# A change to a kernel

A Trainium2 kernel in Tile for eight cores. Each change is traced through the code before it is run; then its result is given, and at the end why.

## The inputs

From the reference program:

~~~python
kernel_name = 'mk_adj_preln_d1_adj_r2_ff9b28'
_drawn_inputs = setup_float32
def setup_float32(seed: int=0):
    np.random.seed(seed)
    _w = jnp.asarray
    def _rec_inputs():
        import jax
        import jax.numpy as jnp
        _gk = jax.random.key(0)
        x = -0.0005963 + 1.001 * jax.random.normal(jax.random.fold_in(_gk, 1), (2048, 256), jnp.float32)
        _w = (1.0 + jnp.arange(2048, dtype=jnp.float32)) ** (-0.5)
        _w = _w / _w.mean()
        _pij = jnp.clip(0.0078125 * _w[:, None] * _w[None, :], 0.0, 1.0)
        _a = jax.random.uniform(jax.random.fold_in(_gk, 2), (2048, 2048)) < _pij
        _af = _a.astype(jnp.float32)
        adj = _af
        return (x, adj)
    x, adj = _rec_inputs()
    def _L0_gnn_setup():
        import jax, jax.numpy as jnp
        import numpy as np
        N = 3072
        D_IN = 256
        D_OUT = 256
        DENSITY = 0.005
        key = jax.random.key(0)
        ks = jax.random.split(key, 12)
        x = jax.random.normal(ks[0], (N, D_IN), dtype=jnp.float32)
        adj_a = (jax.random.uniform(ks[1], (N, N)) < DENSITY).astype(jnp.float32)
        adj_b = (jax.random.uniform(ks[2], (N, N)) < DENSITY).astype(jnp.float32)
        W_sa = jax.random.normal(ks[3], (D_IN, D_OUT), dtype=jnp.float32) * (1.414 / np.sqrt(D_IN + D_OUT))
        a_sa = jax.random.normal(ks[4], (1, 2 * D_OUT), dtype=jnp.float32) * (1.414 / np.sqrt(1 + 2 * D_OUT))
        stdv = 1.0 / np.sqrt(D_OUT)
        W_gcnb = jax.random.uniform(ks[5], (D_IN, D_OUT), minval=-stdv, maxval=stdv, dtype=jnp.float32)
        b_gcnb = jax.random.uniform(ks[6], (D_OUT,), minval=-stdv, maxval=stdv, dtype=jnp.float32)
        s = 1.0 / np.sqrt(2 * D_IN)
        Wa = jax.random.uniform(ks[7], (1, 2 * D_IN), minval=-s, maxval=s, dtype=jnp.float32)
        ba = jax.random.uniform(ks[8], (1,), minval=-s, maxval=s, dtype=jnp.float32)
        Wb = jax.random.uniform(ks[9], (1, 2 * D_IN), minval=-s, maxval=s, dtype=jnp.float32)
        bb = jax.random.uniform(ks[10], (1,), minval=-s, maxval=s, dtype=jnp.float32)
        return {'x': x, 'adj_a': adj_a, 'adj_b': adj_b, 'W_sa': W_sa, 'a_sa': a_sa, 'W_gcnb': W_gcnb, 'b_gcnb': b_gcnb, 'Wa': Wa, 'ba': ba, 'Wb': Wb, 'bb': bb}
    _L0_gnn_all = _L0_gnn_setup()
    _L0_gnn_in = {k: v for k, v in _L0_gnn_all.items() if k in ('W_sa', 'a_sa', 'W_gcnb', 'b_gcnb', 'Wa', 'ba', 'Wb', 'bb')}
    del _L0_gnn_all
    return {'x': x, 'adj': adj, 'L0_gnn_W_sa': _L0_gnn_in['W_sa'], 'L0_gnn_a_sa': _L0_gnn_in['a_sa'], 'L0_gnn_W_gcnb': _L0_gnn_in['W_gcnb'], 'L0_gnn_b_gcnb': _L0_gnn_in['b_gcnb'], 'L0_gnn_Wa': _L0_gnn_in['Wa'], 'L0_gnn_ba': _L0_gnn_in['ba'], 'L0_gnn_Wb': _L0_gnn_in['Wb'], 'L0_gnn_bb': _L0_gnn_in['bb']}
def setup_float32(seed=0):
    import zlib
    import numpy as np
    out = dict(_drawn_inputs(seed))
    spreads = {}
    factors = {'L0_gnn_W_sa': 2.942, 'L0_gnn_a_sa': 8.0, 'L0_gnn_b_gcnb': 23.426, 'L0_gnn_Wa': 4.262}
    for name, (base, spread) in spreads.items():
        noise = np.random.default_rng([zlib.crc32(name.encode()), seed]).standard_normal(out[name].shape)
        drawn = base * np.exp(spread * noise) if base else spread * noise
        out[name] = jnp.asarray(drawn.astype(out[name].dtype))
    for name, factor in factors.items():
        out[name] = (out[name] * factor).astype(out[name].dtype)
    return out
def setup_inputs():
    return {k: jnp.asarray(v).astype(jnp.bfloat16) for k, v in setup_float32(0).items()}
~~~

## The kernel

This version passes the check below.

~~~python
from concourse import mybir
from concourse.masks import make_identity
from concourse.libnrt import logical_to_physical_core_id, PhysicalAddress, get_dma_mask_from_physical
F32 = mybir.dt.float32
BF = mybir.dt.bfloat16
F16 = mybir.dt.float16
OP = mybir.AluOpType
ACT = mybir.ActivationFunctionType
C8 = ("core_a", "core_b", "hbm")
def input_shard_spec():
    return {"x": (C8, None), "adj": (C8, None)}
def kernel(tc, ins, outs):
    nc = tc.nc
    x, adj, out = ins["x"], ins["adj"], outs[0]
    W_sa, a_sa, W_g, b_g = ins["L0_gnn_W_sa"], ins["L0_gnn_a_sa"], ins["L0_gnn_W_gcnb"], ins["L0_gnn_b_gcnb"]
    Wa, ba, Wb, bb = ins["L0_gnn_Wa"], ins["L0_gnn_ba"], ins["L0_gnn_Wb"], ins["L0_gnn_bb"]
    D = 256
    ET_ = mybir.EngineType
    with tc.sbuf_pool(name="sb", bufs=1) as p, tc.psum_pool(name="rot", bufs=4) as rp, \
            tc.psum_pool(name="acc", bufs=1) as accp, \
            tc.manual_schedule(engines={ET_.PE, ET_.DVE, ET_.Activation, ET_.Pool, ET_.SP}):
        xs = p.tile([128, 2, D], BF, name="xs")
        arow = p.tile([1, 512], BF, name="arow")
        rows = p.tile([1, 512 * 2 + 256 + 2], BF, name="rows")
        wsa = p.tile([128, 2, D], BF, name="wsa")
        ad = [p.tile([128, 2, 512], BF, name="ad%d" % k) for k in range(4)]
        wg = p.tile([128, 2, D], BF, name="wg")
        av = adj[:, :].rearrange("(t p) j -> p t j", p=128)
        nc.sync.dma_start(out=xs[:], in_=x[:, :].rearrange("(t p) d -> p t d", p=128))
        nc.scalar.dma_start(out=wsa[:], in_=W_sa[:, :].rearrange("(k p) d -> p k d", p=128))
        nc.sync.dma_start(out=arow[:], in_=a_sa[:, :])
        def load_adj(eng, k):
            eng.dma_start(out=ad[k][:], in_=av[:, :, k * 512:(k + 1) * 512])
        load_adj(nc.scalar, 0)
        load_adj(nc.sync, 1)
        nc.sync.dma_start(out=rows[:, 0:512], in_=Wa[:, :])
        nc.sync.dma_start(out=rows[:, 512:1024], in_=Wb[:, :])
        load_adj(nc.sync, 2)
        nc.sync.dma_start(out=rows[:, 1024:1280], in_=b_g[:].unsqueeze(0))
        nc.sync.dma_start(out=rows[:, 1280:1281], in_=ba[:].unsqueeze(0))
        nc.sync.dma_start(out=rows[:, 1281:1282], in_=bb[:].unsqueeze(0))
        epst = p.tile([128, 1], F32, name="epst")
        nc.vector.memset(epst[:], 1e-5)
        sq = p.tile([128, 4], F32, name="sq")
        nc.scalar.activation(sq[:, 2:3], epst[:], ACT.Sqrt)
        ones = p.tile([128, 256], BF, name="ones")
        nc.vector.memset(ones[:], 1.0)
        ident = p.tile([128, 128], BF, name="ident")
        make_identity(nc, ident[:])
        lneps = p.tile([128, 1], F32, name="lneps")
        nc.vector.memset(lneps[:], -11.512925464970229)
        oall = p.tile([128, 2, 8, 256], BF, name="oall")
        hall = [p.tile([128, 8, D], BF, name="hall%d" % t) for t in range(2)]
        wall = [p.tile([128, 8, D + 2], BF, name="wall%d" % t) for t in range(2)]
        srall = p.tile([128, 8, 4], F32, name="srall")
        y = p.tile([128, 2, D], BF, name="y")
        AH = accp.tile([128, 2, 256], F32, name="AH")
        EH = [accp.tile([128, D + 2], F32, name="EH%d" % i) for i in range(2)]
        PB = accp.tile([128, 2, D], F32, name="PB")
        def bank(shape, dt, name):
            return rp.tile(shape, dt, name=name, tag="rot")
        def warm(n):
            for _ in range(n):
                nc.tensor.matmul(PB[:, 0, :], ones[:, 0:128], ones[:], start=True, stop=True)
        st = p.tile([128, 2, 6], F32, name="st")
        mv = p.tile([128, 2, 2], F32, name="mv")
        rstd = p.tile([128, 2], F32, name="rstd")
        g = p.tile([128, 2, D], BF, name="g")
        h = [p.tile([128, D], BF, name="h%d" % t) for t in range(2)]
        nc.vector.bn_stats(st[:, 0, :], xs[:, 0, :])
        nc.vector.bn_aggr(mv[:, 0, :], st[:, 0, :])
        nc.scalar.activation(sq[:, 0:1], mv[:, 0, 1:2], ACT.Sqrt, bias=epst[:])
        nc.vector.bn_stats(st[:, 1, :], xs[:, 1, :])
        nc.vector.tensor_scalar(g[:, 0, :], xs[:, 0, :], mv[:, 0, 0:1], 0.0, op0=OP.subtract, op1=OP.max)
        nc.vector.reciprocal(rstd[:, 0:1], sq[:, 0:1])
        nc.vector.bn_aggr(mv[:, 1, :], st[:, 1, :])
        nc.vector.tensor_scalar_mul(h[0][:], g[:, 0, :], rstd[:, 0:1])
        warm(10)
        pac = bank([128, 2, 2], F32, "pac")
        for ko in range(2):
            for s_ in range(2):
                nc.tensor.matmul(pac[:, ko, s_:s_ + 1], arow[0:1, s_ * 256 + ko * 128:s_ * 256 + (ko + 1) * 128], ones[0:1, 0:1], start=True, stop=True)
        acol = p.tile([128, 2, 2], BF, name="acol")
        nc.scalar.copy(acol[:], pac[:])
        wsaT = p.tile([128, 2, D], BF, name="wsaT")
        pw = bank([128, 2, D], BF, "pw")
        for k in range(2):
            for ko in range(2):
                nc.tensor.transpose(pw[:, ko, k * 128:(k + 1) * 128], wsa[:, k, ko * 128:(ko + 1) * 128], ident[:])
        nc.scalar.activation(sq[:, 1:2], mv[:, 1, 1:2], ACT.Sqrt, bias=epst[:])
        nc.scalar.copy(wsaT[:], pw[:])
        nc.scalar.activation(sq[:, 3:4], sq[:, 2:3], ACT.Exp)
        nc.vector.tensor_scalar(g[:, 1, :], xs[:, 1, :], mv[:, 1, 0:1], 0.0, op0=OP.subtract, op1=OP.max)
        nc.vector.reciprocal(rstd[:, 1:2], sq[:, 1:2])
        nc.vector.tensor_scalar_mul(h[1][:], g[:, 1, :], rstd[:, 1:2])
        hw = [p.tile([128, D + 2], BF, name="hw%d" % t) for t in range(2)]
        for t in range(2):
            nc.gpsimd.memset(hw[t][:, D:D + 2], 1.0)
        adT = p.tile([128, 2, 8, 256], BF, name="adT")
        Q = p.tile([128, 2, 8, 256], BF, name="Q")
        pts = {}
        def adj_t(k):
            pt = bank([128, 2, 2, 256], BF, "pt")
            for r in range(2):
                for t in range(2):
                    for ih in range(2):
                        c = (r * 2 + t) * 128
                        nc.tensor.transpose(pt[:, t, r, ih * 128:(ih + 1) * 128], ad[k][:, ih, c:c + 128], ident[:])
            pts[k] = pt
        def adj_evac(k, on_act):
            sl = adT[:, :, 2 * k:2 * k + 2, :]
            (nc.scalar.copy if on_act else nc.vector.tensor_copy)(sl, pts[k][:])
        def adj_mask(k):
            nc.vector.tensor_scalar(Q[:, :, 2 * k:2 * k + 2, :], adT[:, :, 2 * k:2 * k + 2, :], 0.0, None, op0=OP.not_equal)
        hT = p.tile([128, 2, 256], BF, name="hT")
        ph = bank([128, 2, 256], BF, "ph")
        def h_transpose(t):
            for k in range(2):
                nc.tensor.transpose(ph[:, k, t * 128:(t + 1) * 128], h[t][:, k * 128:(k + 1) * 128], ident[:])
        pwl = bank([128, 2, 2], F32, "pwl")
        warm(2)
        h_transpose(0)
        warm(1)
        h_transpose(1)
        for k in range(2):
            for ko in range(2):
                nc.tensor.matmul(pwl[:, k, :], wsaT[:, ko, k * 128:(k + 1) * 128], acol[:, ko, :], start=(ko == 0), stop=(ko == 1))
        wc = p.tile([128, 2, 2], BF, name="wc")
        nc.vector.tensor_copy(hT[:], ph[:])
        nc.vector.tensor_copy(wc[:], pwl[:])
        adj_t(0)
        prow = bank([128, 2, 2], F32, "prow")
        for t in range(2):
            for k in range(2):
                nc.tensor.matmul(prow[:, t, :], hT[:, k, t * 128:(t + 1) * 128], wc[:, k, :], start=(k == 0), stop=(k == 1))
        wl = p.tile([128, 2, 128], BF, name="wl")
        nc.vector.tensor_copy(wl[:], wc[:, :, 0:1].to_broadcast([128, 2, 128]))
        sr = p.tile([128, 4], F32, name="sr")
        nc.vector.tensor_scalar_mul(sr[:, 0:2], prow[:, :, 1], 100.0 / 99.0)
        nc.vector.tensor_scalar_mul(sr[:, 2:4], prow[:, :, 1], 1.0 / 99.0)
        nc.vector.memset(ad[3][0:1, 0, 0:1], 0.0)
        load_adj(nc.sync, 3)
        psl = bank([128, 256], F32, "psl")
        for k in range(2):
            nc.tensor.matmul(psl[:], wl[:, k, :], hT[:, k, :], start=(k == 0), stop=(k == 1))
        SL = p.tile([128, 256], F16, name="SL")
        nc.vector.tensor_copy(SL[:], psl[:])
        adj_evac(0, True)
        adj_t(1)
        adj_evac(1, True)
        slown = p.tile([128, 2], F32, name="slown")
        nc.scalar.copy(slown[:], prow[:, :, 0])
        pg = bank([128, 8], F32, "pg")
        for n, base in enumerate((0, 512)):
            for q in range(4):
                nc.tensor.matmul(pg[:, n * 4 + q:n * 4 + q + 1], rows[0:1, base + q * 128:base + (q + 1) * 128], ones[0:1, 0:1], start=True, stop=True)
        pgv = pg[:].rearrange("p (n h k) -> p h k n", n=2, h=2)
        wcol = p.tile([128, 2, 2, 2], BF, name="wcol")
        nc.scalar.copy(wcol[:], pgv)
        phw = bank([128, 2, D], F32, "phw")
        for t in range(2):
            for k in range(2):
                nc.tensor.matmul(phw[:, t, :], hT[:, k, t * 128:(t + 1) * 128], wsa[:, k, :], start=(t == 0 and k == 0), stop=(t == 1 and k == 1))
        for t in range(2):
            nc.scalar.copy(hw[t][:, 0:D], phw[:, t, :])
        adj_t(2)
        with tc.collective(replica_groups=[list(range(8))], shared_outs=[srall[:], hall[0][:], hall[1][:], wall[0][:], wall[1][:], oall[:]], sems=7) as cc:
            s = cc.sems
            def gather(dst, src, sem):
                inc = cc.remote_dma_broadcast_einops(dst[:], src[:], remote_sem=sem, repeat="R p f -> S p R f")
                cc.wait_inc(sem, inc, acquire=[dst[:]])
            gather(hall[0], h[0], s[1])
            gather(srall, sr, s[0])
            gather(hall[1], h[1], s[2])
            gather(wall[0], hw[0], s[5])
            gather(wall[1], hw[1], s[6])
            M = p.tile([128, 2, 8, 256], F16, name="M")
            X = p.tile([128, 2, 8, 256], BF, name="X")
            ET = p.tile([128, 2, 8, 256], BF, name="ET")
            def m_part(ts, rs):
                for t in ts:
                    for r in rs:
                        nc.vector.tensor_scalar(M[:, t, r, :], SL[:], srall[:, r, t:t + 1], srall[:, r, 2 + t:3 + t], op0=OP.add, op1=OP.max)
            def sel(a, ts, rs):
                return a[:, ts[0]:ts[-1] + 1, rs[0]:rs[-1] + 1, :]
            def x_part(ts, rs):
                nc.scalar.activation(sel(X, ts, rs), sel(M, ts, rs), ACT.Exp, scale=-0.99)
            def tt_part(eng, ts, rs):
                eng.tensor_tensor(sel(ET, ts, rs), sel(X, ts, rs), sel(Q, ts, rs), op=OP.mult)
            def a_part(t, rs, start=False, stop=False):
                for r in rs:
                    for k in range(2):
                        nc.tensor.matmul(AH[:, k, :], hall[t][:, r, k * 128:(k + 1) * 128], adT[:, t, r, :],
                                         start=(start and r == rs[0] and k == 0), stop=(stop and r == rs[-1] and k == 1))
            def e_part(ih, t, rs, start=False, stop=False):
                for r in rs:
                    nc.tensor.matmul(EH[ih][:], ET[:, t, r, ih * 128:(ih + 1) * 128], wall[t][:, r, :],
                                     start=(start and r == rs[0]), stop=(stop and r == rs[-1]))
            xh = p.tile([128, 2, D], F32, name="xh")
            nc.gpsimd.tensor_scalar_add(xh[:], xs[:], 0.5)
            m_part([0], range(0, 3))
            x_part([0], range(0, 3))
            adj_evac(2, False)
            adj_mask(0)
            m_part([0], range(3, 6))
            x_part([0], range(3, 6))
            adj_mask(1)
            nc.vector.memset(wg[0:1, 0, 0:1], 0.0)
            nc.sync.dma_start(out=wg[:], in_=W_g[:, :].rearrange("(k p) d -> p k d", p=128))
            tt_part(nc.vector, [0], range(0, 3))
            adj_mask(2)
            tt_part(nc.gpsimd, [0], range(3, 6))
            m_part([1], range(0, 3))
            a_part(0, range(0, 6), start=True)
            for ih in range(2):
                nc.tensor.matmul(PB[:, ih, :], ones[0:1, 0:128], rows[:, 1024:1280], start=(ih == 0), stop=False)
            prow2 = bank([128, 2, 2], F32, "prow2")
            for t in range(2):
                nc.tensor.matmul(prow2[:, t, :], ones[0:1, 0:128], rows[0:1, 1280:1282], start=(t == 0), stop=False)
            for t in range(2):
                for k in range(2):
                    nc.tensor.matmul(prow2[:, t, :], hT[:, k, t * 128:(t + 1) * 128], wcol[:, 1, k, :], start=False, stop=(t == 1 and k == 1))
            gown = p.tile([128, 2, 2], F32, name="gown")
            nc.scalar.copy(gown[:], prow2[:])
            eps = p.tile([128, 2], F32, name="eps")
            nc.scalar.activation(eps[:], slown[:], ACT.Exp, scale=0.01, bias=lneps[:])
            a_part(1, range(0, 6))
            adj_t(3)
            adj_evac(3, True)
            x_part([1], range(0, 3))
            m_part([1], range(3, 6))
            x_part([1], range(3, 6))
            tt_part(nc.gpsimd, [1], range(0, 3))
            m_part([0, 1], range(6, 8))
            adj_mask(3)
            tt_part(nc.vector, [1], range(3, 6))
            e_part(0, 0, range(0, 3), start=True)
            e_part(1, 0, range(0, 3), start=True)
            a_part(0, range(6, 8))
            a_part(1, range(6, 8), stop=True)
            AHs = p.tile([128, 2, 256], BF, name="AHs")
            nc.scalar.copy(AHs[:], AH[:])
            x_part([0, 1], range(6, 8))
            tt_part(nc.vector, [0, 1], range(6, 8))
            e_part(0, 0, range(3, 6))
            e_part(1, 0, range(3, 6))
            e_part(0, 1, range(0, 3))
            e_part(1, 1, range(0, 3))
            PG = bank([128, 2, 2], F32, "PG")
            for ih in range(2):
                for k in range(2):
                    nc.tensor.matmul(PG[:, ih, :], AHs[:, k, ih * 128:(ih + 1) * 128], wcol[:, 0, k, :], start=(ih == 0 and k == 0), stop=(ih == 1 and k == 1))
            for ih in range(2):
                for k in range(2):
                    nc.tensor.matmul(PB[:, ih, :], AHs[:, k, ih * 128:(ih + 1) * 128], wg[:, k, :], start=False, stop=(ih == 1 and k == 1))
            e_part(0, 1, range(3, 6))
            e_part(0, 0, range(6, 8))
            e_part(0, 1, range(6, 8), stop=True)
            e_part(1, 1, range(3, 6))
            e_part(1, 0, range(6, 8))
            e_part(1, 1, range(6, 8), stop=True)
            gl = p.tile([128, 2, 2], F32, name="gl")
            gt = p.tile([128, 2, 2], F32, name="gt")
            gate = p.tile([128, 2, 2], F32, name="gate")
            z1 = p.tile([128, 2, D], F32, name="z1")
            nc.vector.tensor_tensor(gl[:], PG[:], gown[:], op=OP.add)
            nc.scalar.activation(gt[:], gl[:], ACT.Tanh, scale=0.5)
            nc.vector.tensor_scalar(gate[:], gt[:], 0.5, 0.5, op0=OP.mult, op1=OP.add)
            for ih in range(2):
                nc.scalar.activation(z1[:, ih, :], PB[:, ih, :], ACT.Copy, scale=gate[:, ih, 1:2])
            den = p.tile([128, 2, 4], F32, name="den")
            z = p.tile([128, 2, D], F32, name="z")
            th = p.tile([128, 2, D], F32, name="th")
            for ih in range(2):
                nc.vector.tensor_tensor(den[:, ih, 0:1], EH[ih][:, D:D + 1], eps[:, ih:ih + 1], op=OP.add)
                nc.vector.reciprocal(den[:, ih, 1:2], den[:, ih, 0:1])
                nc.vector.tensor_tensor(den[:, ih, 2:3], den[:, ih, 1:2], gate[:, ih, 0:1], op=OP.mult)
                nc.vector.scalar_tensor_tensor(z[:, ih, :], EH[ih][:, 0:D], den[:, ih, 2:3], z1[:, ih, :], op0=OP.mult, op1=OP.add)
                nc.scalar.activation(th[:, ih, :], z[:, ih, :], ACT.Tanh, scale=0.5)
                nc.vector.scalar_tensor_tensor(y[:, ih, :], th[:, ih, :], 0.5, xh[:, ih, :], op0=OP.mult, op1=OP.add)
            ov = out[:, :].rearrange("(r t p) d -> p t r d", r=8, t=2)
            for arm in tc.SwitchCoreId([mybir.EngineType.Pool, mybir.EngineType.SP], n=128):
                rank = arm.logical % 8
                pd = logical_to_physical_core_id(arm.logical - rank, arm.node_id_4, trn_type="TRN2")
                dst = PhysicalAddress.from_phys(pd, node_id=arm.node_id_4)
                mask = get_dma_mask_from_physical(arm.pa.phys, pd)
                for ih in range(2):
                    if rank:
                        cc.remote_dma(oall[:, ih, rank], y[:, ih], remote_sem=s[3 + ih], pid=dst.pnc, routing_id=dst.rid, dma_engine_mask=mask)
                if rank == 0:
                    for ih in range(2):
                        tot = sum(bin(get_dma_mask_from_physical(logical_to_physical_core_id(arm.logical + r, arm.node_id_4, trn_type="TRN2"), pd)).count("1") for r in range(1, 8))
                        cc.wait_inc(s[3 + ih], tot, acquire=[oall[:, ih]])
                        nc.sync.dma_start(out=ov[:, ih, 1:8], in_=oall[:, ih, 1:8])
            for ih in range(2):
                nc.scalar.dma_start(out=ov[:, ih, 0], in_=y[:, ih])
~~~

## The check

Each version is built for the chip and then run in the instruction-level simulator with its race detector on. The run must end, and the outputs must be finite and agree with the reference within bounds. A version can fail by a data race, a semaphore race, a deadlock, NaN or inf, wrong values, a read of memory that it has not written, or a refusal by the build. The simulator fills memory that was never written with NaN and refuses most reads of bytes that still belong to an earlier tile. Tile gives a tile its slot at its first write; tiles of one tag take their slots in the order in which the code first writes them, while other ready work may be reordered; a deadlock over slots is found when the kernel is built.

## Change 1, to the kernel above

~~~diff
--- before.py
+++ after.py
@@ -21,24 +21,27 @@
             tc.manual_schedule(engines={ET_.PE, ET_.DVE, ET_.Activation, ET_.Pool, ET_.SP}):
         xs = p.tile([128, 2, D], BF, name="xs")
         arow = p.tile([1, 512], BF, name="arow")
-        rows = p.tile([1, 512 * 2 + 256 + 2], BF, name="rows")
+        rows = p.tile([1, 512 * 2], BF, name="rows")
+        brow = p.tile([1, D + 2], BF, name="brow")
         wsa = p.tile([128, 2, D], BF, name="wsa")
         ad = [p.tile([128, 2, 512], BF, name="ad%d" % k) for k in range(4)]
-        wg = p.tile([128, 2, D], BF, name="wg")
+        wg = p.tile([128, 2, D + 2], BF, name="wg")
         av = adj[:, :].rearrange("(t p) j -> p t j", p=128)
+        def load_adj(eng, k):
+            eng.dma_start(out=ad[k][:], in_=av[:, :, k * 512:(k + 1) * 512])
         nc.sync.dma_start(out=xs[:], in_=x[:, :].rearrange("(t p) d -> p t d", p=128))
         nc.scalar.dma_start(out=wsa[:], in_=W_sa[:, :].rearrange("(k p) d -> p k d", p=128))
         nc.sync.dma_start(out=arow[:], in_=a_sa[:, :])
-        def load_adj(eng, k):
-            eng.dma_start(out=ad[k][:], in_=av[:, :, k * 512:(k + 1) * 512])
         load_adj(nc.scalar, 0)
         load_adj(nc.sync, 1)
+        nc.sync.dma_start(out=wg[:, :, 0:D], in_=W_g[:, :].rearrange("(k p) d -> p k d", p=128))
         nc.sync.dma_start(out=rows[:, 0:512], in_=Wa[:, :])
         nc.sync.dma_start(out=rows[:, 512:1024], in_=Wb[:, :])
         load_adj(nc.sync, 2)
-        nc.sync.dma_start(out=rows[:, 1024:1280], in_=b_g[:].unsqueeze(0))
-        nc.sync.dma_start(out=rows[:, 1280:1281], in_=ba[:].unsqueeze(0))
-        nc.sync.dma_start(out=rows[:, 1281:1282], in_=bb[:].unsqueeze(0))
+        load_adj(nc.sync, 3)
+        nc.sync.dma_start(out=brow[:, 0:D], in_=b_g[:].unsqueeze(0))
+        nc.sync.dma_start(out=brow[:, D:D + 1], in_=ba[:].unsqueeze(0))
+        nc.sync.dma_start(out=brow[:, D + 1:D + 2], in_=bb[:].unsqueeze(0))
         epst = p.tile([128, 1], F32, name="epst")
         nc.vector.memset(epst[:], 1e-5)
         sq = p.tile([128, 4], F32, name="sq")
@@ -50,18 +53,21 @@
         lneps = p.tile([128, 1], F32, name="lneps")
         nc.vector.memset(lneps[:], -11.512925464970229)
         oall = p.tile([128, 2, 8, 256], BF, name="oall")
-        hall = [p.tile([128, 8, D], BF, name="hall%d" % t) for t in range(2)]
+        gall = [p.tile([128, 8, D + 2], BF, name="gall%d" % t) for t in range(2)]
         wall = [p.tile([128, 8, D + 2], BF, name="wall%d" % t) for t in range(2)]
         srall = p.tile([128, 8, 4], F32, name="srall")
         y = p.tile([128, 2, D], BF, name="y")
-        AH = accp.tile([128, 2, 256], F32, name="AH")
+        gw = [p.tile([128, D + 2], BF, name="gw%d" % t) for t in range(2)]
+        hw = [p.tile([128, D + 2], BF, name="hw%d" % t) for t in range(2)]
+        for t in range(2):
+            nc.gpsimd.memset(hw[t][:, D:D + 2], 1.0)
+        PA = [accp.tile([128, D + 2], F32, name="PA%d" % i) for i in range(2)]
         EH = [accp.tile([128, D + 2], F32, name="EH%d" % i) for i in range(2)]
-        PB = accp.tile([128, 2, D], F32, name="PB")
         def bank(shape, dt, name):
             return rp.tile(shape, dt, name=name, tag="rot")
         def warm(n):
             for _ in range(n):
-                nc.tensor.matmul(PB[:, 0, :], ones[:, 0:128], ones[:], start=True, stop=True)
+                nc.tensor.matmul(PA[0][:, 0:256], ones[:, 0:128], ones[:], start=True, stop=True)
         st = p.tile([128, 2, 6], F32, name="st")
         mv = p.tile([128, 2, 2], F32, name="mv")
         rstd = p.tile([128, 2], F32, name="rstd")
@@ -76,12 +82,12 @@
         nc.vector.bn_aggr(mv[:, 1, :], st[:, 1, :])
         nc.vector.tensor_scalar_mul(h[0][:], g[:, 0, :], rstd[:, 0:1])
         warm(10)
-        pac = bank([128, 2, 2], F32, "pac")
+        pac = EH[0][:, 0:4].rearrange("p (k s) -> p k s", k=2)
         for ko in range(2):
             for s_ in range(2):
                 nc.tensor.matmul(pac[:, ko, s_:s_ + 1], arow[0:1, s_ * 256 + ko * 128:s_ * 256 + (ko + 1) * 128], ones[0:1, 0:1], start=True, stop=True)
         acol = p.tile([128, 2, 2], BF, name="acol")
-        nc.scalar.copy(acol[:], pac[:])
+        nc.scalar.copy(acol[:], pac)
         wsaT = p.tile([128, 2, D], BF, name="wsaT")
         pw = bank([128, 2, D], BF, "pw")
         for k in range(2):
@@ -93,9 +99,6 @@
         nc.vector.tensor_scalar(g[:, 1, :], xs[:, 1, :], mv[:, 1, 0:1], 0.0, op0=OP.subtract, op1=OP.max)
         nc.vector.reciprocal(rstd[:, 1:2], sq[:, 1:2])
         nc.vector.tensor_scalar_mul(h[1][:], g[:, 1, :], rstd[:, 1:2])
-        hw = [p.tile([128, D + 2], BF, name="hw%d" % t) for t in range(2)]
-        for t in range(2):
-            nc.gpsimd.memset(hw[t][:, D:D + 2], 1.0)
         adT = p.tile([128, 2, 8, 256], BF, name="adT")
         Q = p.tile([128, 2, 8, 256], BF, name="Q")
         pts = {}
@@ -112,162 +115,139 @@
             (nc.scalar.copy if on_act else nc.vector.tensor_copy)(sl, pts[k][:])
         def adj_mask(k):
             nc.vector.tensor_scalar(Q[:, :, 2 * k:2 * k + 2, :], adT[:, :, 2 * k:2 * k + 2, :], 0.0, None, op0=OP.not_equal)
-        hT = p.tile([128, 2, 256], BF, name="hT")
-        ph = bank([128, 2, 256], BF, "ph")
+        hT = p.tile([128, 2, 2, 128], BF, name="hT")
+        wc = p.tile([128, 2, 4], BF, name="wc")
+        pg = EH[0][:, 8:16]
+        pgv = pg.rearrange("p (n h k) -> p h k n", n=2, h=2)
+        pwl = EH[1][:, 0:4].rearrange("p (k s) -> p k s", k=2)
+        prow = PA[1][:, 0:8].rearrange("p (t n) -> p t n", t=2)
+        warm(2)
         def h_transpose(t):
+            ph = bank([128, 2, 128], BF, "ph")
             for k in range(2):
-                nc.tensor.transpose(ph[:, k, t * 128:(t + 1) * 128], h[t][:, k * 128:(k + 1) * 128], ident[:])
-        pwl = bank([128, 2, 2], F32, "pwl")
-        warm(2)
+                nc.tensor.transpose(ph[:, k, :], h[t][:, k * 128:(k + 1) * 128], ident[:])
+            nc.vector.tensor_copy(hT[:, t], ph[:])
         h_transpose(0)
         warm(1)
-        h_transpose(1)
         for k in range(2):
             for ko in range(2):
                 nc.tensor.matmul(pwl[:, k, :], wsaT[:, ko, k * 128:(k + 1) * 128], acol[:, ko, :], start=(ko == 0), stop=(ko == 1))
-        wc = p.tile([128, 2, 2], BF, name="wc")
-        nc.vector.tensor_copy(hT[:], ph[:])
-        nc.vector.tensor_copy(wc[:], pwl[:])
+        h_transpose(1)
+        nc.vector.tensor_copy(wc[:, :, 0:2], pwl)
+        for n, base in enumerate((0, 512)):
+            for q in range(4):
+                nc.tensor.matmul(pg[:, n * 4 + q:n * 4 + q + 1], rows[0:1, base + q * 128:base + (q + 1) * 128], ones[0:1, 0:1], start=True, stop=True)
+        nc.vector.tensor_copy(wg[:, :, D:D + 2], pgv[:, 0])
+        nc.vector.tensor_copy(wc[:, :, 2:4], pgv[:, 1])
         adj_t(0)
-        prow = bank([128, 2, 2], F32, "prow")
-        for t in range(2):
+        pgw = []
+        for t in range(2):
+            t_ = bank([128, D + 2], F32, "pgw%d" % t)
             for k in range(2):
-                nc.tensor.matmul(prow[:, t, :], hT[:, k, t * 128:(t + 1) * 128], wc[:, k, :], start=(k == 0), stop=(k == 1))
-        wl = p.tile([128, 2, 128], BF, name="wl")
-        nc.vector.tensor_copy(wl[:], wc[:, :, 0:1].to_broadcast([128, 2, 128]))
+                nc.tensor.matmul(t_[:], hT[:, t, k, :], wg[:, k, :], start=(k == 0), stop=(k == 1))
+            pgw.append(t_)
+            if t == 0:
+                for t2 in range(2):
+                    for k in range(2):
+                        nc.tensor.matmul(prow[:, t2, :], hT[:, t2, k, :], wc[:, k, :], start=(t2 == 0 and k == 0), stop=(t2 == 1 and k == 1))
+        for t in range(2):
+            nc.scalar.copy(gw[t][:], pgw[t][:])
         sr = p.tile([128, 4], F32, name="sr")
         nc.vector.tensor_scalar_mul(sr[:, 0:2], prow[:, :, 1], 100.0 / 99.0)
         nc.vector.tensor_scalar_mul(sr[:, 2:4], prow[:, :, 1], 1.0 / 99.0)
-        nc.vector.memset(ad[3][0:1, 0, 0:1], 0.0)
-        load_adj(nc.sync, 3)
-        psl = bank([128, 256], F32, "psl")
-        for k in range(2):
-            nc.tensor.matmul(psl[:], wl[:, k, :], hT[:, k, :], start=(k == 0), stop=(k == 1))
+        wl = p.tile([128, 2, 128], BF, name="wl")
+        nc.vector.tensor_copy(wl[:], wc[:, :, 0:1].to_broadcast([128, 2, 128]))
+        own = p.tile([128, 2, 4], F32, name="own")
+        nc.vector.tensor_copy(own[:], prow)
+        psl = bank([128, 2, 128], F32, "psl")
+        for t in range(2):
+            for k in range(2):
+                nc.tensor.matmul(psl[:, t, :], wl[:, k, :], hT[:, t, k, :], start=(t == 0 and k == 0), stop=(t == 1 and k == 1))
         SL = p.tile([128, 256], F16, name="SL")
-        nc.vector.tensor_copy(SL[:], psl[:])
+        nc.vector.tensor_copy(SL[:], psl[:].rearrange("p t i -> p (t i)"))
         adj_evac(0, True)
         adj_t(1)
-        adj_evac(1, True)
-        slown = p.tile([128, 2], F32, name="slown")
-        nc.scalar.copy(slown[:], prow[:, :, 0])
-        pg = bank([128, 8], F32, "pg")
-        for n, base in enumerate((0, 512)):
-            for q in range(4):
-                nc.tensor.matmul(pg[:, n * 4 + q:n * 4 + q + 1], rows[0:1, base + q * 128:base + (q + 1) * 128], ones[0:1, 0:1], start=True, stop=True)
-        pgv = pg[:].rearrange("p (n h k) -> p h k n", n=2, h=2)
-        wcol = p.tile([128, 2, 2, 2], BF, name="wcol")
-        nc.scalar.copy(wcol[:], pgv)
-        phw = bank([128, 2, D], F32, "phw")
-        for t in range(2):
-            for k in range(2):
-                nc.tensor.matmul(phw[:, t, :], hT[:, k, t * 128:(t + 1) * 128], wsa[:, k, :], start=(t == 0 and k == 0), stop=(t == 1 and k == 1))
-        for t in range(2):
-            nc.scalar.copy(hw[t][:, 0:D], phw[:, t, :])
-        adj_t(2)
-        with tc.collective(replica_groups=[list(range(8))], shared_outs=[srall[:], hall[0][:], hall[1][:], wall[0][:], wall[1][:], oall[:]], sems=7) as cc:
+        with tc.collective(replica_groups=[list(range(8))], shared_outs=[srall[:], gall[0][:], gall[1][:], wall[0][:], wall[1][:], oall[:]], sems=7) as cc:
             s = cc.sems
             def gather(dst, src, sem):
                 inc = cc.remote_dma_broadcast_einops(dst[:], src[:], remote_sem=sem, repeat="R p f -> S p R f")
                 cc.wait_inc(sem, inc, acquire=[dst[:]])
-            gather(hall[0], h[0], s[1])
             gather(srall, sr, s[0])
-            gather(hall[1], h[1], s[2])
-            gather(wall[0], hw[0], s[5])
-            gather(wall[1], hw[1], s[6])
+            gather(gall[0], gw[0], s[1])
+            gather(gall[1], gw[1], s[2])
             M = p.tile([128, 2, 8, 256], F16, name="M")
             X = p.tile([128, 2, 8, 256], BF, name="X")
             ET = p.tile([128, 2, 8, 256], BF, name="ET")
-            def m_part(ts, rs):
-                for t in ts:
-                    for r in rs:
-                        nc.vector.tensor_scalar(M[:, t, r, :], SL[:], srall[:, r, t:t + 1], srall[:, r, 2 + t:3 + t], op0=OP.add, op1=OP.max)
-            def sel(a, ts, rs):
-                return a[:, ts[0]:ts[-1] + 1, rs[0]:rs[-1] + 1, :]
-            def x_part(ts, rs):
-                nc.scalar.activation(sel(X, ts, rs), sel(M, ts, rs), ACT.Exp, scale=-0.99)
-            def tt_part(eng, ts, rs):
-                eng.tensor_tensor(sel(ET, ts, rs), sel(X, ts, rs), sel(Q, ts, rs), op=OP.mult)
-            def a_part(t, rs, start=False, stop=False):
+            def m_part(t, rs):
                 for r in rs:
-                    for k in range(2):
-                        nc.tensor.matmul(AH[:, k, :], hall[t][:, r, k * 128:(k + 1) * 128], adT[:, t, r, :],
-                                         start=(start and r == rs[0] and k == 0), stop=(stop and r == rs[-1] and k == 1))
+                    nc.vector.tensor_scalar(M[:, t, r, :], SL[:], srall[:, r, t:t + 1], srall[:, r, 2 + t:3 + t], op0=OP.add, op1=OP.max)
+            def x_part(t, rs):
+                gs = slice(rs[0], rs[-1] + 1)
+                nc.scalar.activation(X[:, t, gs, :], M[:, t, gs, :], ACT.Exp, scale=-0.99)
+            def tt_part(eng, t, rs):
+                gs = slice(rs[0], rs[-1] + 1)
+                eng.tensor_tensor(ET[:, t, gs, :], X[:, t, gs, :], Q[:, t, gs, :], op=OP.mult)
+            def a_part(t, rs, stop=False):
+                for r in rs:
+                    for ih in range(2):
+                        nc.tensor.matmul(PA[ih][:], adT[:, t, r, ih * 128:(ih + 1) * 128], gall[t][:, r, :],
+                                         start=False, stop=(stop and r == rs[-1]))
             def e_part(ih, t, rs, start=False, stop=False):
                 for r in rs:
                     nc.tensor.matmul(EH[ih][:], ET[:, t, r, ih * 128:(ih + 1) * 128], wall[t][:, r, :],
                                      start=(start and r == rs[0]), stop=(stop and r == rs[-1]))
+            G0, G1 = range(0, 4), range(4, 8)
+            adj_t(2)
+            phw = bank([128, 2, D], F32, "phw")
+            for t in range(2):
+                for k in range(2):
+                    nc.tensor.matmul(phw[:, t, :], hT[:, t, k, :], wsa[:, k, :], start=(t == 0 and k == 0), stop=(t == 1 and k == 1))
+            for ih in range(2):
+                nc.tensor.matmul(PA[ih][:], ones[0:1, 0:128], brow[:], start=True, stop=False)
+            adj_t(3)
+            adj_evac(1, False)
+            adj_evac(2, True)
+            m_part(0, G0)
+            adj_mask(0)
+            x_part(0, G0)
+            adj_evac(3, False)
+            m_part(0, G1)
+            for t in range(2):
+                nc.scalar.copy(hw[t][:, 0:D], phw[:, t, :])
+            gather(wall[0], hw[0], s[5])
+            gather(wall[1], hw[1], s[6])
             xh = p.tile([128, 2, D], F32, name="xh")
             nc.gpsimd.tensor_scalar_add(xh[:], xs[:], 0.5)
-            m_part([0], range(0, 3))
-            x_part([0], range(0, 3))
-            adj_evac(2, False)
-            adj_mask(0)
-            m_part([0], range(3, 6))
-            x_part([0], range(3, 6))
+            x_part(0, G1)
+            eps = p.tile([128, 2], F32, name="eps")
+            nc.scalar.activation(eps[:], own[:, :, 0], ACT.Exp, scale=0.01, bias=lneps[:])
             adj_mask(1)
-            nc.vector.memset(wg[0:1, 0, 0:1], 0.0)
-            nc.sync.dma_start(out=wg[:], in_=W_g[:, :].rearrange("(k p) d -> p k d", p=128))
-            tt_part(nc.vector, [0], range(0, 3))
+            tt_part(nc.vector, 0, G0)
             adj_mask(2)
-            tt_part(nc.gpsimd, [0], range(3, 6))
-            m_part([1], range(0, 3))
-            a_part(0, range(0, 6), start=True)
-            for ih in range(2):
-                nc.tensor.matmul(PB[:, ih, :], ones[0:1, 0:128], rows[:, 1024:1280], start=(ih == 0), stop=False)
-            prow2 = bank([128, 2, 2], F32, "prow2")
-            for t in range(2):
-                nc.tensor.matmul(prow2[:, t, :], ones[0:1, 0:128], rows[0:1, 1280:1282], start=(t == 0), stop=False)
-            for t in range(2):
-                for k in range(2):
-                    nc.tensor.matmul(prow2[:, t, :], hT[:, k, t * 128:(t + 1) * 128], wcol[:, 1, k, :], start=False, stop=(t == 1 and k == 1))
-            gown = p.tile([128, 2, 2], F32, name="gown")
-            nc.scalar.copy(gown[:], prow2[:])
-            eps = p.tile([128, 2], F32, name="eps")
-            nc.scalar.activation(eps[:], slown[:], ACT.Exp, scale=0.01, bias=lneps[:])
-            a_part(1, range(0, 6))
-            adj_t(3)
-            adj_evac(3, True)
-            x_part([1], range(0, 3))
-            m_part([1], range(3, 6))
-            x_part([1], range(3, 6))
-            tt_part(nc.gpsimd, [1], range(0, 3))
-            m_part([0, 1], range(6, 8))
             adj_mask(3)
-            tt_part(nc.vector, [1], range(3, 6))
-            e_part(0, 0, range(0, 3), start=True)
-            e_part(1, 0, range(0, 3), start=True)
-            a_part(0, range(6, 8))
-            a_part(1, range(6, 8), stop=True)
-            AHs = p.tile([128, 2, 256], BF, name="AHs")
-            nc.scalar.copy(AHs[:], AH[:])
-            x_part([0, 1], range(6, 8))
-            tt_part(nc.vector, [0, 1], range(6, 8))
-            e_part(0, 0, range(3, 6))
-            e_part(1, 0, range(3, 6))
-            e_part(0, 1, range(0, 3))
-            e_part(1, 1, range(0, 3))
-            PG = bank([128, 2, 2], F32, "PG")
-            for ih in range(2):
-                for k in range(2):
-                    nc.tensor.matmul(PG[:, ih, :], AHs[:, k, ih * 128:(ih + 1) * 128], wcol[:, 0, k, :], start=(ih == 0 and k == 0), stop=(ih == 1 and k == 1))
-            for ih in range(2):
-                for k in range(2):
-                    nc.tensor.matmul(PB[:, ih, :], AHs[:, k, ih * 128:(ih + 1) * 128], wg[:, k, :], start=False, stop=(ih == 1 and k == 1))
-            e_part(0, 1, range(3, 6))
-            e_part(0, 0, range(6, 8))
-            e_part(0, 1, range(6, 8), stop=True)
-            e_part(1, 1, range(3, 6))
-            e_part(1, 0, range(6, 8))
-            e_part(1, 1, range(6, 8), stop=True)
+            m_part(1, G0)
+            x_part(1, G0)
+            tt_part(nc.gpsimd, 0, G1)
+            m_part(1, G1)
+            x_part(1, G1)
+            tt_part(nc.vector, 1, G0)
+            tt_part(nc.vector, 1, G1)
+            a_part(0, range(8))
+            a_part(1, range(8), stop=True)
+            e_part(0, 0, range(8), start=True)
             gl = p.tile([128, 2, 2], F32, name="gl")
             gt = p.tile([128, 2, 2], F32, name="gt")
             gate = p.tile([128, 2, 2], F32, name="gate")
             z1 = p.tile([128, 2, D], F32, name="z1")
-            nc.vector.tensor_tensor(gl[:], PG[:], gown[:], op=OP.add)
+            for ih in range(2):
+                nc.vector.tensor_tensor(gl[:, ih, :], PA[ih][:, D:D + 2], own[:, ih, 2:4], op=OP.add)
             nc.scalar.activation(gt[:], gl[:], ACT.Tanh, scale=0.5)
             nc.vector.tensor_scalar(gate[:], gt[:], 0.5, 0.5, op0=OP.mult, op1=OP.add)
             for ih in range(2):
-                nc.scalar.activation(z1[:, ih, :], PB[:, ih, :], ACT.Copy, scale=gate[:, ih, 1:2])
+                nc.scalar.activation(z1[:, ih, :], PA[ih][:, 0:D], ACT.Copy, scale=gate[:, ih, 1:2])
+            e_part(0, 1, range(8), stop=True)
+            e_part(1, 0, range(8), start=True)
+            e_part(1, 1, range(8), stop=True)
             den = p.tile([128, 2, 4], F32, name="den")
             z = p.tile([128, 2, D], F32, name="z")
             th = p.tile([128, 2, D], F32, name="th")
~~~

### Trace

1. Hunks in order.
 - `rows` shrinks to [1,1024]; new `brow` [1,258]; `wg` grows to [128,2,258]; the `wg` and `ad[3]` loads move to the start, and the two gating memsets go.
 - `hall` becomes `gall` [128,8,258]; `gw` is new; the `hw` memsets move up; PSUM `AH` and `PB` become `PA[0]`, `PA[1]`; `warm` targets `PA[0]`.
 - `pac`, `pg` move into `EH[0]`, `pwl` into `EH[1]`, `prow` into `PA[1]`; tag `rot` loses them.
 - `hT` is [128,2(t),2(k),128]; `wc` has 4 columns; `pgw0/1` form h@[W_g|gate columns]; `own` replaces `slown` and `gown`.
 - The gathers become srall, gall0, gall1, then later wall0, wall1. Mask, exp and product work is split in two halves of four ranks. `PG`, `AHs`, `prow2`, `wcol` go.

2. Bank count. `accp` holds PA0, PA1, EH0, EH1, each 258*4 = 1032 bytes, one padded bank each. `rot` has 4 slots, and the largest tiles (`pt` bf16 2*2*256*2 = 2048 bytes, `phw` 2*256*4 = 2048) fit one bank. The total is 8 of 8. SBUF growth is tens of bytes per partition, while `wcol`, `AHs` and `gown` leave.

3. Do the `rot` slots form a cycle? First writes run pw, ph0, ph1, pt0, pgw0, pgw1, psl, pt1, pt2, phw, pt3.
 - pgw0 needs pw, released by `nc.scalar.copy(wsaT[:], pw[:])`.
 - pgw1 needs ph0 and psl needs ph1, both released by `nc.vector.tensor_copy(hT[:, t], ph[:])`.
 - pt1 needs one slot free, and on ACT the two `gw` copies come before `adj_evac(0, True)`; those need only pgw0 and pgw1, earlier on PE.
 - pt2 and phw need two more slots, released by the second `gw` copy, `adj_evac(0, True)` or the `SL` copy, all written earlier.
 - pt3 needs psl, released by the `SL` copy, which precedes `adj_evac(1, False)` on DVE.
 At `adj_t(3)` the live tiles are pt1, pt2, phw, pt3: exactly four. Every release needed is written earlier than its allocation, so no slot cycle exists.

4. Engine cycles across the collective. ACT runs gw0, gw1, evac0, evac2, x(0,G0), hw copies, x(0,G1). x(0,G0) needs m(0,G0) on DVE, which needs srall. The srall send needs `sr`, written before the collective. The wall sends need the hw copies, hence x(0,G0), hence srall from all ranks; nothing on the srall side needs wall. On DVE, `adj_evac(3, False)` needs `adj_t(3)` on PE, behind phw and the two brow matmuls; these need `brow` DMAs and the DVE reads of `prow`, earlier on DVE. Even if Pool blocks at each wait, its later `xh` and `tt_part(nc.gpsimd, 0, G1)` are not needed by anything feeding the gathers. No core can wait on a later stage of another.

5. Written bits in the shared accumulators.
 - `pac`: four single matmuls with start and stop into columns 0-3. Each clears bits, not data, as the Trainium skill's PSUM page states, so earlier columns stay readable.
 - `pg`: columns 8-15 of the same bank, also single matmuls. They follow the ACT copy into `acol`: is that guarded? Same tile, same bank, two engines, so the dependency is tracked per bank. `acol` is needed by the earlier `pwl` matmuls on PE as well, which come ahead of `pg` in PE order, so the copy is finished anyway.
 - `pwl`: k=0 starts, accumulates and closes; k=1 starts afterwards and clears the bits of finished columns only.
 - `prow`: only (t2=0,k=0) starts. At (t2=1,k=0) columns 4-7 have clear bits and are overwritten; k=1 adds. Nothing else writes PA[1] meanwhile, since `warm` hits PA[0] and pgw0/pgw1 have their own banks.
 - `psl`: same pattern, start at (0,0) only, disjoint columns.

6. PA accumulation. `matmul(PA[ih][:], ones[0:1, 0:128], brow[:], start=True, stop=False)` opens each bank and sets bits on all 258 columns. `a_part` always has start=False; t=0 r=0..7 then t=1 r=0..7, stop at r=7. Does the PA[1] opening destroy `prow`? Its readers `sr` (two) and `own` are DVE instructions written earlier on the same tile, so the opening waits on them; later code reads `own`, not `prow`. EH0 starts at `e_part(0,0)` r=0, after the DVE reads of `pg`; EH1 likewise at `e_part(1,0)` after the `pwl` read.

7. First-write checks.
 - `wg`: 0:256 by DMA, 256:258 by DVE from `pgv[:, 0]`, both before pgw.
 - `wc`: 0:2 from pwl, 2:4 from `pgv[:, 1]`, before prow.
 - `brow`: 0:256, 256, 257 by three DMAs, all 258 covered.
 - `rows`: 0:1024 by two DMAs; the reads reach 512+512 = 1024.
 - `hw`: 256:258 by Pool, 0:256 by ACT, before the wall sends.
 - `gw`: all 258 by ACT. `gall` is in `shared_outs` and is acquired after its wait.
 - `ad[3]`: loaded whole before `adj_t(3)`.

8. Index algebra. `pg` index n*4+h*2+k rearranged to p h k n: `pgv[:, 0]` is [p,k,n], half 0 of Wa and Wb; half 1 goes to own nodes. Old code used `wcol[:, 0]` on the aggregate and `wcol[:, 1]` on own rows: the same. Now PA = adj@(h@[W_g|half 0]) + [b_g, ba, bb], equal to the old PB and PG plus the biases formerly in `prow2`. `own[:, ih, 2:4]` is the bias-free own half, so each bias counts once. Column 0 of `wc` feeds `wl` and `eps`, column 1 feeds `sr`, as before.
 adT[p,t,r,i] holds adj[i,(2r+t)*128+p]; as lhsT with 128 columns at ih it gives rows i, and `gall[t][:, r, :]` supplies row (2r+t)*128+p. Contraction indices agree.

9. Masks and halves. G0 = 0..3 needs masks 0 and 1; both precede `tt_part(nc.vector, 0, G0)`. G1 = 4..7 needs masks 2 and 3, written before the Pool product. Evacuations: 0 and 2 on ACT, 1 and 3 on DVE, each before its mask. All 16 (t,r) blocks of M, X and ET are written: t=0 G0,G1; t=1 G0,G1. PE reads ET under tracked dependencies.

10. Operand legality. `gl` adds PSUM PA and SBUF `own`: one PSUM input. Pool touches only SBUF (`xh`, `ET`, `X`, `Q`, memsets). K=1 matmuls have both operands on partition 0. N = 258 is under 512. `ph[:, k, :]` runs are 128 bf16, even and aligned, so paired transpose writes land correctly. All two-input DVE operations start at partition 0.

11. Bank conflicts at the tail. DVE reads PA for `gl`, both ih; ACT reads PA for `z1` only with `gate`, which depends on `gl` through `gt`. So ACT and DVE never meet in PA. EH banks are read by DVE alone, and `e_part(1, ...)` runs on a different bank from EH0's readers.

12. Semaphores. Indices 0,1,2,5,6 each serve one gather, 3 and 4 the output; sems=7 covers them. Each is raised only by its own gather or output sends, so no foreign increment can satisfy its wait. The builder's placement of these waits is not printed, but the pattern per gather is intact.

13. Precision. `gw` is rounded to bf16 before a sum in fp32 PSUM, where formerly the aggregate was rounded after its sum. The per-term relative error is of the same order, and tanh bounds the outputs. A large drift is not indicated.

14. Weighing. No fault was reached. The riskiest new access is `prow` inside PA[1], later reopened as an accumulator; it closes on `nc.vector.tensor_copy(own[:], prow)` preceding the brow matmul with a tracked dependency. The remaining doubt is the unseen collective code around the late wall gathers. The forecast is that the version passes.

Verdict before the run: it passes the check (chance of passing: 88 in 100).

### Result

The version passed the check.

## Why change 1 passed

A near version read memory that it had not written, or went out of bounds:

~~~text
concourse.bass_interp.WorkerFailure: Worker process crashed during simulation: 1 (exit code 1), 2 (exit code 1), 3 (exit code 1), 6 (exit code 1), 7 (exit code 1), 8 (exit code 1)
Worker 1 raised RuntimeError: Attempt to read data for sbuf tensor hw0_150 (id: 30) accessed memory that's partially uninitialized
(The other workers' errors are in this exception's `raised`, and on stderr.)
~~~

From that version to this one:

~~~diff
--- before.py
+++ after.py
@@ -176,8 +176,4 @@
             gather(gall[0], gw[0], s[1])
             gather(gall[1], gw[1], s[2])
-            gather(wall[0], hw[0], s[5])
-            gather(wall[1], hw[1], s[6])
-            xh = p.tile([128, 2, D], F32, name="xh")
-            nc.gpsimd.tensor_scalar_add(xh[:], xs[:], 0.5)
             M = p.tile([128, 2, 8, 256], F16, name="M")
             X = p.tile([128, 2, 8, 256], BF, name="X")
@@ -219,4 +215,8 @@
             for t in range(2):
                 nc.scalar.copy(hw[t][:, 0:D], phw[:, t, :])
+            gather(wall[0], hw[0], s[5])
+            gather(wall[1], hw[1], s[6])
+            xh = p.tile([128, 2, D], F32, name="xh")
+            nc.gpsimd.tensor_scalar_add(xh[:], xs[:], 0.5)
             x_part(0, G1)
             eps = p.tile([128, 2], F32, name="eps")
~~~

The place that could most easily break is the late send of `hw`. Each `hw[t]` has 258 columns, filled by two writers: `nc.gpsimd.memset(hw[t][:, D:D + 2], 1.0)` fills 256 and 257, and `nc.scalar.copy(hw[t][:, 0:D], phw[:, t, :])` fills 0 to 255. Change 1 moves that copy inside the collective, after `x_part(0, G0)`. Here `gather(wall[0], hw[0], s[5])` follows the copies, so its read of `hw[0]` is ordered after both writers.

The near version kept both wall gathers directly after `gather(gall[1], gw[1], s[2])`, ahead of the copies. A dependency reaches back only to writes already issued in the code, so that send depended on the memset alone. The message, "sbuf tensor hw0_150" and "partially uninitialized", fits: 2 columns written, 256 not. It names only worker 1's tensor, and not the reading instruction; the send is the reader, since no other line of the kernel reads `hw`.

In the kernel before change 1, the copies stood before `with tc.collective`, ahead of every gather. `cc.wait_inc` by default holds no engine; it makes this core's later accesses to `wall` wait. `xh` moved too, but reads only `xs`. The deciding rule, read after write in code order, comes from the code and the message.

On a chip. No chip run of this version is shown, and a pass in the simulator leaves that open.

The trace in hindsight. The forecast was right. Step 7 decided it: it lists `hw` as "256:258 by Pool, 0:256 by ACT, before the wall sends", which is the order the near version lacked. Step 4 adds that the sends need those copies.

Two side remarks are false, and neither bears on the forecast. Step 1 says that the mask work is split in two halves of four ranks: only `m_part`, `x_part` and `tt_part` are, while `adj_mask` still works on pairs of ranks, as step 9 counts it. Step 13 says that tanh bounds the outputs: it bounds only the `th` term, to which `xh` is added.

Recounted: 11 first writes over four `rot` slots, 8 PSUM banks, 7 semaphores, 16 blocks of M, X and ET; net SBUF growth is 80 bytes per partition before padding.

Step 12 left the placement of waits open, and step 14 left a doubt about the late wall gathers; the pass settles both for the simulator. Step 14 ranked `prow` in `PA[1]` as riskiest, where the near run failed at `hw`. Step 13 judged the precision by estimate; the pass settles it for these inputs.

To carry over. When a change moves the writes of a collective's source tile later, check that every column has its writer above the send in the code; a memset of a few columns leaves the tile only partly written.
